# Adapter output stage rebuilt in token-major layout with the residual accumulated on the TensorE, and the adapter matmuls rescheduled

A Trainium2 kernel in raw Bass, reviewed for correctness before it was run.

## The reference

~~~python
import numpy as np
import jax
import jax.numpy as jnp
def _softmax(x, axis=-1):
    return jax.nn.softmax(x, axis=axis)
def _gelu(x):
    return jax.nn.gelu(x, approximate=True)
def _silu(x):
    return jax.nn.silu(x)
def _sigmoid(x):
    return jax.nn.sigmoid(x)
def _layernorm(x, axis=-1, eps=1e-05):
    m = jnp.mean(x, axis=axis, keepdims=True)
    v = jnp.var(x, axis=axis, keepdims=True)
    return (x - m) / jnp.sqrt(v + eps)
def _scatter_add(tgt, idx, src, axis=0):
    return tgt.at[idx].add(src)
def _segment_sum(src, seg, n):
    return jax.ops.segment_sum(src, seg, n)
kernel_name = 'mk_cond_resid_d2_seqx_r4_f5b6bb'
def setup_inputs(seed: int=0):
    np.random.seed(seed)
    _w = jnp.asarray
    def _rec_inputs():
        import jax
        import jax.numpy as jnp
        _rk = jax.random.key(seed)
        x = -0.000125 + 0.9999 * jax.random.normal(jax.random.fold_in(_rk, 1), (16, 256, 256), jnp.float32)
        _lenS = 256 - jax.random.randint(jax.random.fold_in(_rk, 7), (16,), 0, max(1, 256 // 4) + 1, jnp.int32)
        _lenS2 = 256 - jax.random.randint(jax.random.fold_in(_rk, 8), (16,), 0, max(1, 256 // 4) + 1, jnp.int32)
        cond_1024 = -0.00493535 + 1.00056 * jax.random.normal(jax.random.fold_in(_rk, 11), (16, 256), jnp.float32)
        return (x, cond_1024)
    x, cond_1024 = _rec_inputs()
    def _L0_cond_setup():
        import jax, jax.numpy as jnp
        import numpy as np
        import math
        D = 256
        H = 256
        key = jax.random.key(seed)
        k1, k2, k3, k4 = jax.random.split(key, 4)
        x = jax.random.normal(k1, (64, 128, D), dtype=jnp.float32)
        h0 = jax.random.normal(k2, (64, H), dtype=jnp.float32)
        Wx = jax.random.normal(k3, (D, 4 * H), dtype=jnp.float32) / math.sqrt(D)
        Wh = jax.random.normal(k4, (H, 4 * H), dtype=jnp.float32) / math.sqrt(H)
        b = jnp.zeros((4 * H,), dtype=jnp.float32)
        return {'x': x, 'h0': h0, 'Wx': Wx, 'Wh': Wh, 'b': b}
    _L0_cond_all = _L0_cond_setup()
    _L0_cond_in = {k: v for k, v in _L0_cond_all.items() if k in ('Wx', 'Wh', 'b')}
    del _L0_cond_all
    def _L1_cond_setup():
        import jax, jax.numpy as jnp
        import numpy as np
        RANK = 8
        LN_EPS = 1e-05
        key = jax.random.key(seed)
        ks = jax.random.split(key, 8)
        B, T, D = (16, 256, 256)
        A = 256
        I = 256
        OUT = D * RANK * 4
        s = 0.02
        return {'x': jax.random.normal(ks[0], (B, T, D), jnp.float32), 'ada_emb': jax.random.normal(ks[1], (B, A), jnp.float32), 'base_up': jax.random.normal(ks[2], (D, D), jnp.float32) * s, 'base_down': jax.random.normal(ks[3], (D, D), jnp.float32) * s, 'ln_gamma': jnp.ones((A,), jnp.float32), 'ln_beta': jnp.zeros((A,), jnp.float32), 'W1': jax.random.normal(ks[4], (A, I), jnp.float32) / np.sqrt(A), 'bias1': jnp.zeros((I,), jnp.float32), 'W2': jax.random.normal(ks[5], (I, OUT), jnp.float32) / np.sqrt(I), 'bias2': jnp.zeros((OUT,), jnp.float32)}
    _L1_cond_all = _L1_cond_setup()
    _L1_cond_in = {k: v for k, v in _L1_cond_all.items() if k in ('base_up', 'base_down', 'ln_gamma', 'ln_beta', 'W1', 'bias1', 'W2', 'bias2')}
    del _L1_cond_all
    return {'x': x, 'cond_1024': cond_1024, 'L0_cond_Wx': _L0_cond_in['Wx'], 'L0_cond_Wh': _L0_cond_in['Wh'], 'L0_cond_b': _L0_cond_in['b'], 'L1_cond_base_up': _L1_cond_in['base_up'], 'L1_cond_base_down': _L1_cond_in['base_down'], 'L1_cond_ln_gamma': _L1_cond_in['ln_gamma'], 'L1_cond_ln_beta': _L1_cond_in['ln_beta'], 'L1_cond_W1': _L1_cond_in['W1'], 'L1_cond_bias1': _L1_cond_in['bias1'], 'L1_cond_W2': _L1_cond_in['W2'], 'L1_cond_bias2': _L1_cond_in['bias2']}
def reference(x, cond_1024, L0_cond_Wx, L0_cond_Wh, L0_cond_b, L1_cond_base_up, L1_cond_base_down, L1_cond_ln_gamma, L1_cond_ln_beta, L1_cond_W1, L1_cond_bias1, L1_cond_W2, L1_cond_bias2):
    import jax
    import jax.numpy as jnp
    def _L0_cond_ref(x, h0, Wx, Wh, b):
        import jax, jax.numpy as jnp
        import numpy as np
        import math
        D = 256
        H = 256
        xz = jnp.einsum('ntd,dk->ntk', x, Wx) + b
        c0 = jnp.zeros_like(h0)
        def step(carry, xz_t):
            prev_h, prev_c = carry
            z = xz_t + prev_h @ Wh
            ai, af, ao, ag = jnp.split(z, 4, axis=1)
            i = jax.nn.sigmoid(ai)
            f = jax.nn.sigmoid(af)
            o = jax.nn.sigmoid(ao)
            g = jnp.tanh(ag)
            next_c = f * prev_c + i * g
            next_h = o * jnp.tanh(next_c)
            return ((next_h, next_c), next_h)
        _, hs = jax.lax.scan(step, (h0, c0), jnp.swapaxes(xz, 0, 1))
        return jnp.swapaxes(hs, 0, 1)
    def _L1_cond_ref(x, ada_emb, base_up, base_down, ln_gamma, ln_beta, W1, bias1, W2, bias2):
        import jax, jax.numpy as jnp
        import numpy as np
        RANK = 8
        LN_EPS = 1e-05
        B, T, D = x.shape
        R = RANK
        mu = jnp.mean(ada_emb, axis=-1, keepdims=True)
        var = jnp.mean(jnp.square(ada_emb - mu), axis=-1, keepdims=True)
        c = (ada_emb - mu) / jnp.sqrt(var + LN_EPS) * ln_gamma + ln_beta
        h = jax.nn.gelu(c @ W1 + bias1, approximate=False)
        w = h @ W2 + bias2
        a1, b1, a2, b2 = [t.reshape(B, D, R) for t in jnp.split(w, 4, axis=-1)]
        u = jnp.einsum('btd,bdr->btr', x, a2)
        mid = jnp.einsum('btd,dl->btl', x, base_down) + jnp.einsum('btr,blr->btl', u, b2)
        mid = jax.nn.gelu(mid, approximate=False)
        v = jnp.einsum('blr,btl->btr', b1, mid)
        out = jnp.einsum('btl,kl->btk', mid, base_up) + jnp.einsum('bkr,btr->btk', a1, v)
        return x + out
    x = x + _L0_cond_ref(x, cond_1024, L0_cond_Wx, L0_cond_Wh, L0_cond_b)
    x = x + _L1_cond_ref(x, cond_1024, L1_cond_base_up, L1_cond_base_down, L1_cond_ln_gamma, L1_cond_ln_beta, L1_cond_W1, L1_cond_bias1, L1_cond_W2, L1_cond_bias2)
    return x
_drawn_inputs = setup_inputs
def setup_inputs(seed=0):
    import zlib
    import numpy as np
    out = dict(_drawn_inputs(seed))
    spreads = {'L0_cond_b': (0.0, 0.1),
     'L1_cond_ln_gamma': (1.0, 0.2),
     'L1_cond_ln_beta': (0.0, 0.1),
     'L1_cond_bias1': (0.0, 0.1),
     'L1_cond_bias2': (0.0, 0.1)}
    factors = {'L1_cond_base_up': 4.036, 'L1_cond_base_down': 3.93}
    for name, (base, spread) in spreads.items():
        noise = np.random.default_rng([zlib.crc32(name.encode()), seed]).standard_normal(out[name].shape)
        drawn = base * np.exp(spread * noise) if base else spread * noise
        out[name] = jnp.asarray(drawn.astype(out[name].dtype))
    for name, factor in factors.items():
        out[name] = (out[name] * factor).astype(out[name].dtype)
    return out
~~~

## The kernel before

This version passed the check below.

Parts that the change does not touch are left out, as marked.

~~~python
from contextlib import ExitStack
import concourse.bass as bass
from concourse import mybir
F32 = mybir.dt.float32
ALU = mybir.AluOpType
ACT = mybir.ActivationFunctionType
AX = mybir.AxisListType
B, T, D, H = 16, 256, 256, 256
G = 4
P = 128
NQ, NM, C = 4, 2, 32
TB = 8
NBLK = T // TB
RANK = 8
GC = 3 * C
OC = NM * C
ZW = NM * GC + OC
OG = NM
XQ = NQ
XW = G * H // XQ
LN_EPS = 1e-5
QUARTERS = (1, 2, 0, 3)
W_STEPS = 6
EARLY = 3
N_PIECES = 8
PIECES = ((0, 0, 0, 2, 2, 4, 5, 7, 8), (0, 1, 2, 3, 4, 5, 6, 7, 8), (0, 1, 3, 4, 5, 6, 6, 6, 8))
EVACUATE_AT = (1, 3, 5, 7)
N_X = 4
WARM_UP = 4
def lstm_adapter(nc, x, cond, Wx, Wh, b, base_up, base_down, gamma, beta, W1, bias1, W2, bias2, out):
    ctx = ExitStack()
    with ctx:
        def sb(name, shape):
            return ctx.enter_context(nc.sbuf_tensor(name, shape, F32))
        def psum(name):
            return ctx.enter_context(nc.psum_tensor(name, [P, 512], F32))
        def sem(name):
            return ctx.enter_context(nc.semaphore(name))
        ident = sb("ident", [P, P])
        zeros = sb("zeros", [P, P])
        ones = sb("ones", [P, P])
# ... lines 42 to 51 left out
        up_raw = sb("up_raw", [P, NM, D])
        up_t = sb("up_t", [P, 2, D])
        a1_t = sb("a1_t", [P, D])
        b2_t = sb("b2_t", [P, D])
        b1_w = sb("b1_w", [P, 2, P])
# ... lines 57 to 78 left out
        gate_o = sb("gate_o", [P, NM * B])
        prod = [sb(f"prod{m}", [P, 2 * B]) for m in range(NM)]
        h_t = [sb(f"h_t{i}", [P, NM, TB, 32]) for i in range(2)]
        xp = [sb(f"xp{i}", [P, NM, P]) for i in range(2)]
        xp_early = [sb(f"xp_early{i}", [P, NM, P]) for i in range(EARLY)]
        lanes = range(2)
        u_own = [sb(f"u_own{i}", [P, P]) for i in lanes]
        v_own = [sb(f"v_own{i}", [P, P]) for i in lanes]
        act_t = [sb(f"act_t{i}", [P, 2, P]) for i in lanes]
        y_t = [sb(f"y_t{i}", [P, NM, P]) for i in lanes]
        y_nat = [[sb(f"y_nat{lane}_{i}", [P, D]) for i in range(2)] for lane in lanes]
        z_bank = [psum(f"z{m}") for m in range(NM)]
        o_bank = psum("z_o")
        aux = psum("aux")
        out_bank = psum("out_bank")
        x_bank = [psum(f"x_bank{i}") for i in range(2)]
        tanc_bank = psum("tanc")
        tanc = [tanc_bank[:, 0:B], o_bank[:, 2 * OC:2 * OC + B]]
        zt = [z_bank[m][:, GC:2 * GC] for m in range(NM)]
        zt_o = o_bank[:, OC:2 * OC]
        mid_bank, up_bank = (aux, x_bank[0]), (out_bank, x_bank[1])
        consts_made = sem("consts_made")
        zeroed = sem("zeroed")
# ... lines 102 to 105 left out
        b_psum = sem("b_psum")
        b_ready, down_ready = sem("b_ready"), sem("down_ready")
        bits_set = sem("bits_set")
        seeds_zeroed = sem("seeds_zeroed")
# ... lines 110 to 119 left out
        seed_loaded = [sem(f"seed_loaded{i}") for i in range(2)]
        both = range(NM)
        seeded = [sem(f"seeded{m}") for m in both]
        seeded_o, zo_ready, gate_o_ready = sem("seeded_o"), sem("zo_ready"), sem("gate_o_ready")
        z_ready = [sem(f"z_ready{m}") for m in both]
        gates_ready = [sem(f"gates_ready{m}") for m in both]
        prod_ready = [sem(f"prod_ready{m}") for m in both]
        cell_ready = [sem(f"cell_ready{m}") for m in both]
        tanc_ready = [sem(f"tanc_ready{m}") for m in both]
        turned = [sem(f"turned{m}") for m in both]
        turned_o = sem("turned_o")
        ht_ready = [sem(f"ht_ready{m}") for m in both]
        xp_ready = sem("xp_ready")
        u_psum, u_ready = ([sem(f"{n}{i}") for i in lanes] for n in ("u_psum", "u_ready"))
        mid_psum, act_ready = ([sem(f"{n}{i}") for i in lanes] for n in ("mid_psum", "act_ready"))
        v_psum, v_ready = ([sem(f"{n}{i}") for i in lanes] for n in ("v_psum", "v_ready"))
        out_psum, y_ready = ([sem(f"{n}{i}") for i in lanes] for n in ("out_psum", "y_ready"))
        yt_psum, y_copied = ([sem(f"{n}{i}") for i in lanes] for n in ("yt_psum", "y_copied"))
        stored = [[sem(f"stored{lane}_{i}") for i in range(2)] for lane in lanes]
        block = ctx.enter_context(nc.Block())
        def gate_cols(t, gate):
            quadrants = t[:, :].rearrange("p (j n) -> p j n", n=ZW)
            if gate == 2:
                return quadrants[:, :, NM * GC:ZW].rearrange("p j (m c) -> p m j c", c=C)
            place = {0: 0, 1: 1, 3: 2}[gate]
            return quadrants[:, :, 0:NM * GC].rearrange("p j (m g c) -> p g m j c", m=NM, c=C)[:, place]
        class Blk:
            def __init__(self, it, par, shift=0):
                self.k = it * 2 + par + shift
                self.par, self.turn, self.p = self.k % 2, self.k // 2, par
            def plus(self, n):
                return Blk(0, 0, self.k + n)
            def at_least(self, n):
                return self.k >= n
            def exists(self):
                return 0 <= self.k < NBLK
        def schedule(one_block):
            for pair in range(NBLK // 2):
                for par in range(2):
                    one_block(Blk(pair, par), pair < NBLK // 2 - 1)
        class Job:
            def __init__(self, blk, lane):
                self.blk, self.lane = blk, lane
                self.seq = blk.plus(-EARLY) if lane == 0 else blk
                self.xp = xp[blk.par] if lane == 0 else xp_early[blk.k]
        def follower(k):
            return Job(k.plus(-1), 0) if k.at_least(EARLY + 1) else None
        def early(k):
            n = k.k - (NBLK - 2)
            return Job(Blk(0, 0, n), 1) if 0 <= n < EARLY else None
        end = Blk(NBLK // 2, 0)
        last, last_early = follower(end), early(end)
        @block.sync
        def _(sp):
# ... lines 174 to 189 left out
            def store_y(a):
                first = a.blk.k * TB
                sp.wait_ge(y_copied[a.lane], a.seq.k + 1)
                sp.dma_start(out[:, first:first + TB, :], y_nat[a.lane][a.seq.par][:, :])\
                  .then_inc(stored[a.lane][a.seq.par], 16)
            by_half = "(m p) n -> p m n"
            def load_cols(dst, src, lo, src_lo, n, name):
# ... lines 197 to 215 left out
            sp.dma_start(b1_col[:, :], bias1.rearrange("(k p) -> p k", p=P),
                         allow_slow_non_contiguous=True).then_inc(w_loaded["w1"], 16)
            load_cols(up_raw, base_up, 0, 0, D, "up")
            load_w2(QUARTERS[0])
            load_seed(Blk(0, 1))
            load_cols(down_raw, base_down, 0, 0, D, "down")
            def one_block(k, front):
                if k.plus(3).exists():
                    load_x(k.plus(3))
# ... lines 225 to 233 left out
                done = follower(k.plus(-1))
                if done and done.seq.exists():
                    store_y(done)
                if early(k):
                    store_y(early(k))
            schedule(one_block)
            store_y(follower(Blk(NBLK // 2 - 1, 1)))
            store_y(last_early)
            store_y(last)
            for lane, jobs in enumerate((NBLK - EARLY, EARLY)):
                for i in range(2):
                    sp.wait_ge(stored[lane][i], 16 * ((jobs + 1 - i) // 2))
        @block.scalar
        def _(act):
            act.wait_ge(zeroed, 1)
            act.activation(gelu_0[:, :], zeros[0:1, 0:1], ACT.Gelu)
            def evacuate_x(f):
                act.wait_ge(xt_psum, f.k + 1)
                if f.at_least(N_X):
                    act.wait_ge(xp_ready, (f.k - N_X + 1) * 2)
                act.activation(x_t[f.k % N_X][:, :, :],
                               aux[:, 0:NM * P].rearrange("p (m t) -> p m t", m=NM), ACT.Copy,
                               scale=2.0).then_inc(xt_ready, 1)
            def seed_bank(buf, s, m):
                act.activation(z_bank[m][:, 0:GC], seed[buf][:, s, GC * m:GC * (m + 1)], ACT.Copy)\
                   .then_inc(seeded[m], 1)
            def seed_o(buf, s):
                act.activation(o_bank[:, 0:OC], seed[buf][:, s, NM * GC:ZW], ACT.Copy).then_inc(seeded_o, 1)
            def gelu_mid(a):
                act.wait_ge(mid_psum[a.lane], a.seq.k + 1)
                if a.seq.at_least(1):
                    act.wait_ge(out_psum[a.lane], a.seq.k)
                act.activation(act_t[a.lane][:, :, :],
                               mid_bank[a.lane][:, 0:2 * P].rearrange("p (l t) -> p l t", l=2),
                               ACT.Gelu).then_inc(act_ready[a.lane], 1)
            def copy_y(a):
                act.wait_ge(yt_psum[a.lane], a.seq.k + 1)
                if a.seq.at_least(2):
                    act.wait_ge(stored[a.lane][a.seq.par], a.seq.turn * 16)
                act.activation(y_nat[a.lane][a.seq.par][:, :], up_bank[a.lane][:, 0:D], ACT.Copy).then_inc(y_copied[a.lane], 1)
            def make_weights(k, s):
                if k == 0 and s == 3:
                    act.wait_ge(w_loaded["w1"], 32)
                    act.wait_ge(hidden_psum, 1)
                    for i in range(2):
                        act.activation(hid_win[:, i, B:2 * B], aux[:, i * B:(i + 1) * B], ACT.Gelu,
                                       bias=b1_col[:, i:i + 1]).then_inc(hidden_ready, 1)
                if k == 0 and s in (4, 5):
                    act.wait_ge(up_psum, s - 3)
                    act.activation(up_t[:, s - 4, :], out_bank[:, 0:D], ACT.Copy).then_inc(up_ready, 1)
                if k >= 1 and ((k - 1) * TB + s) % W_STEPS == W_STEPS - 1:
                    n = ((k - 1) * TB + s) // W_STEPS
# ... lines 286 to 288 left out
                    if q == 0:
                        ins = act.activation(a1_t[:, :], src, ACT.Copy)
                    elif q == 1:
                        ins = act.activation(w_tmp[:, 0, :], src, ACT.Copy)
                    elif q == 2:
                        ins = act.activation(w_tmp[:, 1, :], src, ACT.Copy, scale=0.5)
                    else:
                        ins = act.activation(b2_t[:, :], src, ACT.Copy)
                    ins.then_inc(w_copied, 1)
# ... lines 298 to 314 left out
            seed_o(0, 0)
            def one_block(k, front):
                a, e, done = follower(k), early(k), follower(k.plus(-1))
                for s in range(TB):
# ... lines 319 to 373 left out
        def _(pe):
            def transpose_x(f, halves):
                if 0 in halves:
                    pe.wait_ge(x_loaded[f.par], (f.turn + 1) * 16)
# ... lines 378 to 381 left out
            def project(f, pieces):
                for i in pieces:
                    q, kc = i // 2, i % 2
                    if i == 0:
                        pe.wait_ge(xt_ready, f.k + 1)
                    if kc == 0 and not f.at_least(1):
                        if q == 0:
                            pe.wait_ge(w_loaded["wx_if"], 16)
# ... lines 390 to 393 left out
                        if q == 3:
                            pe.wait_ge(wx_ready, 1)
                    if kc == 0 and (f.at_least(1) or q >= 2):
                        pe.wait_ge(xz_ready, f.k * XQ + (q - 1))
                    ins = pe.matmul(x_bank[q % 2][:, 0:XW], x_t[f.k % N_X][:, kc, :], wx[:, kc, q * XW:(q + 1) * XW],
# ... lines 399 to 401 left out
            def down_rank(a):
                if a.lane == 0 and a.seq.at_least(1):
                    pe.wait_ge(v_ready[0], a.seq.k)
                pe.wait_ge(wt_ready, 2)
                pe.wait_ge(xp_ready, a.blk.k * 2 + 2)
                for m in both:
                    ins = pe.matmul(mid_bank[a.lane][:, 0:P], a2_w[:, m, :], a.xp[:, m, :],
                                    start=(m == 0), stop=(m == 1))
                ins.then_inc(u_psum[a.lane], 1)
            def down_full(a, parts):
                for i in parts:
                    l, part = divmod(i, 3)
                    if i == 0:
                        pe.wait_ge(w_copied, 4)
                        pe.wait_ge(down_ready, 1)
                        pe.wait_ge(u_ready[a.lane], a.seq.k + 1)
                    cols = slice(l * P, (l + 1) * P)
                    lhs, rhs = ((down[:, part, cols], a.xp[:, part, :]) if part < 2 else
                                (b2_t[:, cols], u_own[a.lane][:, :]))
                    ins = pe.matmul(mid_bank[a.lane][:, cols], lhs, rhs, start=(part == 0), stop=(part == 2))
                    if i == 5:
                        ins.then_inc(mid_psum[a.lane], 1)
            def up_rank(a):
                pe.wait_ge(act_ready[a.lane], a.seq.k + 1)
                for l in range(2):
                    ins = pe.matmul(mid_bank[a.lane][:, 0:P], b1_w[:, l, :], act_t[a.lane][:, l, :],
                                    start=(l == 0), stop=(l == 1))
                ins.then_inc(v_psum[a.lane], 1)
            def up_full(a, parts):
                for i in parts:
                    m, part = divmod(i, 3)
                    if i == 0:
                        if a.seq.at_least(1):
                            pe.wait_ge(y_copied[a.lane], a.seq.k)
                        pe.wait_ge(up_ready, 2)
                        pe.wait_ge(v_ready[a.lane], a.seq.k + 1)
                    cols = slice(m * P, (m + 1) * P)
                    lhs, rhs = ((up_t[:, part, cols], act_t[a.lane][:, part, :]) if part < 2 else
                                (a1_t[:, cols], v_own[a.lane][:, :]))
                    ins = pe.matmul(up_bank[a.lane][:, cols], lhs, rhs, start=(part == 0), stop=(part == 2))
                    if i == 5:
                        ins.then_inc(out_psum[a.lane], 1)
            def transpose_y(a, halves):
                if 0 in halves:
                    pe.wait_ge(y_ready[a.lane], a.seq.k + 1)
                for m in halves:
                    ins = pe.transpose(up_bank[a.lane][:, m * P:(m + 1) * P], y_t[a.lane][:, m, :], ident[:, :])
                if 1 in halves:
                    ins.then_inc(yt_psum[a.lane], 1)
            def make_weights(k, s):
                if k == 0 and s == 2:
                    pe.wait_ge(ln_step, 7)
                    pe.wait_ge(xt_ready, 3)
                    for i in range(2):
                        ins = pe.transpose(aux[:, i * B:(i + 1) * B], c_norm[:, i * P:(i + 1) * P], ident[0:B, 0:B])
                    ins.then_inc(cond_t_psum, 1)
                if k == 0 and s == 3:
                    pe.wait_ge(w_loaded["w1"], 32)
# ... lines 460 to 465 left out
                if k == 0 and s in (4, 5):
                    if s == 4:
                        pe.wait_ge(w_loaded["up"], 16)
                    else:
                        pe.wait_ge(up_ready, 1)
                    for m in both:
                        ins = pe.transpose(out_bank[:, m * P:(m + 1) * P], up_raw[:, m, (s - 4) * P:(s - 3) * P],
                                           ident[:, :])
                    ins.then_inc(up_psum, 1)
                if k >= 1:
                    n, i = divmod((k - 1) * TB + s, W_STEPS)
                    q, odd, part = QUARTERS[n], i // 3, i % 3
                    if n == 0 and i == 0:
                        pe.wait_ge(w_loaded["b2row"], 16)
# ... lines 480 to 497 left out
                if k == 2 and s in (2, 6):
                    n = s // 4
                    pe.wait_ge(w_copied, n + 1)
                    if n == 0:
                        pe.wait_ge(xt_ready, k + 3)
                    else:
                        pe.wait_ge(wt_ready, 1)
                    for i in range(2):
                        ins = pe.transpose(aux[:, i * P:(i + 1) * P], w_tmp[:, n, i * P:(i + 1) * P], ident[:, :])
                    ins.then_inc(wt_psum, 1)
            pe.wait_ge(zeroed, 1)
            for i in range(WARM_UP):
                ins = pe.matmul((*z_bank, o_bank)[i % 3][:, 0:GC], zeros[:, :], zeros[:, 0:GC], start=True, stop=True)
            ins.then_inc(bits_set, 1)
            pe.wait_ge(consts_made, 6)
            transpose_x(Blk(0, 0), both)
            pe.wait_ge(w_loaded["b"], 16)
            for i, bank in enumerate((out_bank, x_bank[1])):
                pe.matmul(bank[:, :], ones[0:1, :], b_row[0:1, i * 2 * H:(i + 1) * 2 * H],
                          start=True, stop=True).then_inc(b_psum, 1)
            project(Blk(0, 0), range(N_PIECES))
            pe.wait_ge(w_loaded["cond"], 16)
            for m in both:
                ins = pe.transpose(out_bank[:, m * B:(m + 1) * B], c_in[:, m * P:(m + 1) * P], ident[0:B, 0:B])
            ins.then_inc(h0_psum, 1)
            transpose_x(Blk(0, 1), both)
            project(Blk(0, 1), range(N_PIECES // 2))
            pe.wait_ge(wh_ready, 1)
            def one_block(k, front):
                a, e, done, f = follower(k), early(k), follower(k.plus(-1)), k.plus(2)
                x_steps = (5, 6) if a else (7, 7)
                pieces = PIECES[2 if a else 1 if k.at_least(1) else 0]
                for s in range(TB):
                    n = k.k * TB + (s + 1)
                    if s > 0:
                        h_prev = h_t[k.par][:, :, s - 1, 0:B]
                    elif k.at_least(1):
                        h_prev = h_t[1 - k.par][:, :, TB - 1, 0:B]
                    else:
                        h_prev = h_first[:, :, 0:B]
                    order = ((0, 0), (1, 0), (0, 1), (1, 1), (0, OG), (1, OG))
                    for i, (kc, m) in enumerate(order):
                        if kc not in [other[0] for other in order[:i]]:
                            pe.wait_ge(ht_ready[kc], n)
                        if kc == 0:
                            pe.wait_ge(seeded_o if m == OG else seeded[m], n)
                        gates_of = wh[:, kc, :].rearrange("p (g u) -> p g u", g=G)
                        for j in range(NQ):
                            rows = slice(32 * j, 32 * j + B)
                            if m == OG:
                                dst = o_bank[rows, 0:OC].rearrange("p (m c) -> p m c", m=NM)
                                rhs = gates_of[:, G - 1, :].rearrange("p (m u) -> p m u", m=NM)[:, :, C * j:C * (j + 1)]
                            else:
                                unit = m * P + C * j
                                dst = z_bank[m][rows, 0:GC].rearrange("p (g c) -> p g c", c=C)
                                rhs = gates_of[:, 0:G - 1, unit:unit + C]
                            ins = pe.matmul(dst, h_prev[:, kc, :], rhs, start=False, stop=(kc == 1),
                                            skip_group_check=True)
                        if kc == 1:
                            ins.then_inc(zo_ready if m == OG else z_ready[m], 1)
                    if s == 0 and done and done.seq.exists():
                        transpose_y(done, (1,))
                    if s == 7 and not front and k.p == 1:
                        pe.wait_ge(v_ready[1], last_early.seq.k)
                        down_rank(last_early)
                    if s in x_steps and k.plus(3).exists():
                        if not k.at_least(1):
                            pe.wait_ge(hidden_ready, 2)
                        if k.at_least(EARLY - 1) and not k.at_least(EARLY):
                            pe.wait_ge(wt_ready, 2)
                        if a and s == x_steps[0]:
                            pe.wait_ge(v_ready[0], a.seq.k + 1)
                        transpose_x(k.plus(3), [m for m in both if x_steps[m] == s])
                    if a:
                        if s == 0:
                            if front:
                                pe.wait_ge(xt_ready, f.k + 1)
                            down_rank(a)
                        if s in (2, 3):
                            down_full(a, range(3 * s - 6, 3 * s - 3))
                        if s == 4:
                            up_rank(a)
                        if s in (5, 6):
                            up_full(a, range(3 * s - 15, 3 * s - 12))
                        if s == 7:
                            transpose_y(a, (0,))
                    if e:
                        if s == 0:
                            pe.wait_ge(xz_ready, NBLK * XQ)
                            down_rank(e)
                        if s in (1, 2):
                            down_full(e, range(0, 5) if s == 1 else range(5, 6))
                        if s == 3:
                            up_rank(e)
                        if s in (4, 5, 6):
                            up_full(e, range(2 * s - 8, 2 * s - 6))
                        if s == 7:
                            transpose_y(e, both)
                    if front:
                        if not k.at_least(1):
                            if s == 0:
                                transpose_x(f, both)
                            if s < 2:
                                project(Blk(0, 1), range(4 + 2 * s, 6 + 2 * s))
                        project(f, range(pieces[s], pieces[s + 1]))
                    if not k.at_least(EARLY + 1):
                        make_weights(k.k, s)
            schedule(one_block)
            transpose_y(follower(Blk(NBLK // 2 - 1, 1)), (1,))
            down_full(last_early, range(0, 4))
            down_rank(last)
            down_full(last_early, range(4, 6))
            down_full(last, range(0, 3))
            up_rank(last_early)
            down_full(last, range(3, 6))
            up_full(last_early, range(0, 3))
            up_rank(last)
            up_full(last_early, range(3, 6))
            up_full(last, range(6))
            transpose_y(last_early, both)
            transpose_y(last, both)
        @block.vector
        def _(dve):
            def evacuate_projection(f, q):
                dve.wait_ge(xz_psum, f.k * XQ + (q + 1))
                if q == 0 and f.at_least(2):
                    dve.wait_ge(seed_loaded[f.par], f.turn * (16 * NQ))
                units = "p (m j c) -> p m j c"
                dve.tensor_tensor(gate_cols(proj[f.par], q), x_bank[q % 2][:, 0:XW].rearrange(units, m=NM, c=C),
                                  b_all[:, q * XW:(q + 1) * XW].rearrange(units, m=NM, c=C), ALU.add)\
                   .then_inc(xz_ready, 1)
            def mask(bank, dst, done):
                dve.tensor_tensor(dst[:, :].rearrange("p (b t) -> p b t", b=B),
                                  bank[:, 0:P].rearrange("p (b t) -> p b t", b=B),
                                  own_row[:, :].unsqueeze(2).to_broadcast([P, B, TB]), ALU.mult).then_inc(done, 1)
            def mask_u(a):
                dve.wait_ge(u_psum[a.lane], a.seq.k + 1)
                mask(mid_bank[a.lane], u_own[a.lane], u_ready[a.lane])
            def mask_v(a):
                dve.wait_ge(v_psum[a.lane], a.seq.k + 1)
                mask(mid_bank[a.lane], v_own[a.lane], v_ready[a.lane])
            def add_residual(a):
                dve.wait_ge(out_psum[a.lane], a.seq.k + 1)
                dve.tensor_tensor(y_t[a.lane][:, :, :], a.xp[:, :, :],
                                  up_bank[a.lane][:, 0:NM * P].rearrange("p (m t) -> p m t", m=NM), ALU.add)\
                   .then_inc(y_ready[a.lane], 1)
            dve.memset(zeros[:, :], 0.0).then_inc(zeroed, 1)
            dve.memset(hid_win[:, :, :], 0.0).then_inc(zeroed, 1)
            for m in both:
                dve.memset(gates[0][m][:, 3 * B:4 * B], 0.0).then_inc(zeroed, 1)
            dve.wait_ge(b_psum, 1)
            dve.tensor_scalar(b_all[:, 0:2 * H], out_bank[:, :], 2.0, None, ALU.mult).then_inc(b_ready, 1)
            dve.wait_ge(b_psum, 2)
            dve.tensor_scalar(b_all[:, 2 * H:3 * H], x_bank[1][:, 0:H], 2.0, None, ALU.mult).then_inc(b_ready, 1)
            dve.tensor_scalar(b_all[:, 3 * H:4 * H], x_bank[1][:, H:2 * H], 4.0, None, ALU.mult).then_inc(b_ready, 1)
            dve.wait_ge(b_ready, 3)
            for q in range(XQ):
                evacuate_projection(Blk(0, 0), q)
            dve.wait_ge(h0_psum, 1)
            for m in both:
                dve.tensor_scalar(h_first[:, m, :], out_bank[:, m * B:(m + 1) * B], 2.0, None, ALU.mult)\
                   .then_inc(ht_ready[m], 1)
# ... lines 660 to 663 left out
            dve.wait_ge(ln_step, 2)
            dve.tensor_scalar(c_mid[:, :], c_in[:, :], c_stat[:, 1:2], None, ALU.add).then_inc(ln_step, 1)
            dve.wait_ge(ln_step, 3)
            dve.tensor_tensor(c_sq[:, :], c_mid[:, :], c_mid[:, :], ALU.mult).then_inc(ln_step, 1)
            dve.wait_ge(ln_step, 4)
            dve.reduce_sum(c_stat[:, 2:3], c_sq[:, :], AX.X).then_inc(ln_step, 1)
            dve.wait_ge(ln_step, 5)
            dve.tensor_scalar(c_stat[:, 3:4], c_stat[:, 2:3], 1.0 / D, LN_EPS, ALU.mult, ALU.add).then_inc(ln_step, 1)
            for q in range(2):
                evacuate_projection(Blk(0, 1), q)
            dve.wait_ge(consts_made, 2)
            dve.reduce_sum(own_row[:, :], ident[:, :].rearrange("p (r b) -> p b r", b=B), AX.X).then_inc(zeroed, 1)
            def turn(m, n):
                dve.wait_ge(z_ready[m], n)
# ... lines 678 to 681 left out
            def cell_products(s, m, n):
                now = gates[s % 2][m]
                dve.wait_ge(gates_ready[m], n)
                dve.scalar_tensor_tensor(prod[m][:, :], now[:, 0:2 * B], 1.0, now[:, 2 * B:4 * B],
                                         ALU.add, ALU.mult).then_inc(prod_ready[m], 1)
            def new_cell(s, m, n):
                dve.wait_ge(prod_ready[m], n)
                dve.scalar_tensor_tensor(gates[(s + 1) % 2][m][:, 3 * B:4 * B], prod[m][:, B:2 * B], 0.5,
                                         prod[m][:, 0:B], ALU.mult, ALU.add).then_inc(cell_ready[m], 1)
            def new_hidden(k, s, m, n):
                if m == 0:
                    dve.wait_ge(gate_o_ready, n)
                dve.wait_ge(tanc_ready[m], n)
                dve.scalar_tensor_tensor(h_t[k.par][:, m, s, 0:B], gate_o[:, B * m:B * (m + 1)], 1.0, tanc[m],
                                         ALU.add, ALU.mult).then_inc(ht_ready[m], 1)
            def make_weights(k, s):
                if k == 0 and s == 0:
# ... lines 699 to 702 left out
                if k == 0 and s == 1:
                    dve.wait_ge(ln_pow, 2)
                    dve.tensor_tensor(c_norm[:, :], c_sq[:, :], c_beta[:, :], ALU.add).then_inc(ln_step, 1)
                if k == 0 and s == 2:
                    dve.wait_ge(cond_t_psum, 1)
                    dve.tensor_copy(c_t[:, :, :], aux[:, 0:2 * B].rearrange("p (k b) -> p k b", k=2))\
                       .then_inc(cond_t_ready, 1)
                if k == 1 and s == 0:
                    dve.wait_ge(w_loaded["down"], 16)
                    dve.tensor_scalar(down[:, :, :], down_raw[:, :, :], 0.5, None, ALU.mult).then_inc(down_ready, 1)
            def one_block(k, front):
                a, e, f = follower(k), early(k), k.plus(2)
                for s in range(TB):
                    n = k.k * TB + (s + 1)
                    if s == 0 and k.at_least(2):
                        dve.wait_ge(xp_ready, k.k * 2 - 2)
                    turn(0, n)
                    turn(1, n)
                    cell_products(s, 0, n)
                    turn_o(n)
                    new_cell(s, 0, n)
                    cell_products(s, 1, n)
                    new_cell(s, 1, n)
                    new_hidden(k, s, 0, n)
                    if s == 7 and not front and k.p == 1:
                        mask_u(last_early)
                    new_hidden(k, s, 1, n)
                    if s == 0 and a:
                        mask_u(a)
                    if s == 0 and e:
                        mask_u(e)
                    if s == 3 and e:
                        mask_v(e)
                    if s == 4 and a:
                        mask_v(a)
                    if s == 6 and a:
                        add_residual(a)
                    if s == 6 and e:
                        add_residual(e)
                    if not k.at_least(1) and s < 2:
                        evacuate_projection(Blk(0, 1), 2 + s)
                    if front and k.at_least(1) and s in EVACUATE_AT:
                        evacuate_projection(f, EVACUATE_AT.index(s))
                    if not k.at_least(1) and s in (2, 5, 6, 7):
                        evacuate_projection(f, max(0, s - 4))
                    if not k.at_least(EARLY + 1):
                        make_weights(k.k, s)
            schedule(one_block)
            mask_u(last)
            mask_v(last_early)
            mask_v(last)
            add_residual(last_early)
            add_residual(last)
        @block.gpsimd
        def _(pool):
            pool.memset(ident[:, :], 0.0).then_inc(consts_made, 1)
            pool.wait_ge(consts_made, 1)
            pool.affine_select(out=ident[:, :], in_=ident[:, :], compare_op=ALU.not_equal, fill=1.0, base=0,
                               pattern=[[-1, P]], channel_multiplier=1).then_inc(consts_made, 1)
            pool.memset(neg_half[:, :], -0.5).then_inc(consts_made, 1)
            pool.memset(one_win[:, :], 0.0).then_inc(consts_made, 1)
            pool.wait_ge(consts_made, 4)
            pool.memset(one_win[:, B:2 * B], 1.0).then_inc(consts_made, 1)
            pool.memset(ones[:, :], 1.0).then_inc(consts_made, 1)
            def add_h(k):
                pool.wait_ge(xt_ready, k.k + 1)
                dst = xp[k.par] if k.at_least(EARLY) else xp_early[k.k]
                if k.at_least(EARLY + 2):
                    pool.wait_ge(y_ready[0], k.k - EARLY - 1)
                for m in both:
                    pool.wait_ge(ht_ready[m], k.k * TB + (TB + 1))
                    tokens = "p (b t) -> p b t"
                    pool.tensor_tensor(dst[:, m, :].rearrange(tokens, b=B),
                                       x_t[k.k % N_X][:, m, :].rearrange(tokens, b=B),
                                       h_t[k.par][:, m, :, 0:B].rearrange("p t b -> p b t"), ALU.add)\
                        .then_inc(xp_ready, 1)
            pool.dma_start(b2_row[:, :, :], bias2.rearrange("(a q n) -> a q n", a=1, q=4)).then_inc(w_loaded["b2row"], 16)
            for i in range(2):
                pool.memset(seed[i][:, :, :], 0.0).then_inc(seeds_zeroed, 1)
            pool.wait_ge(ln_step, 6)
            pool.tensor_tensor(c_stat[:, 4:5], c_stat[:, 3:4], neg_half[:, :], ALU.pow).then_inc(ln_pow, 1)
            def one_block(k, front):
                add_h(k)
            schedule(one_block)
_INS = ["x", "cond_1024", "L0_cond_Wx", "L0_cond_Wh", "L0_cond_b", "L1_cond_base_up", "L1_cond_base_down",
        "L1_cond_ln_gamma", "L1_cond_ln_beta", "L1_cond_W1", "L1_cond_bias1", "L1_cond_W2", "L1_cond_bias2"]
def kernel(**inputs):
# ... lines 790 to 792 left out
    from concourse.bass_utils import run_bass_kernel_spmd as _run
    nc = _bacc.Bacc("TRN2", target_bir_lowering=False, num_devices=1)
    arrays, args = {}, []
    for name in _INS:
        a = _np.ascontiguousarray(inputs[name])
        arrays[f"in_{name}"] = a
        args.append(nc.dram_tensor(f"in_{name}", a.shape, _mybir.dt.from_np(a.dtype), kind="ExternalInput").ap())
    args.append(nc.dram_tensor("out_0", (B, T, D), F32, kind="ExternalOutput").ap())
# ... lines 801 to 804 left out
~~~

## The change

The adapter's second half is to produce each block's output directly as tokens by features, so the final transposes, the residual add on the VectorE and the `y_t` buffers disappear. The residual `xp` enters the PSUM sum through an identity matmul, beside the `up_t` and `a1_t` products. The pieces that do not need `u`, `v` or the GELU result are issued earlier and spread over the recurrence steps, with each wait placed at the piece that consumes the value. The semaphores `out_psum`, `y_ready` and `yt_psum` collapse into one `y_psum` per lane.

~~~diff
--- before.py
+++ after.py
@@ -22,9 +22,10 @@
 QUARTERS = (1, 2, 0, 3)
 W_STEPS = 6
 EARLY = 3
 N_PIECES = 8
-PIECES = ((0, 0, 0, 2, 2, 4, 5, 7, 8), (0, 1, 2, 3, 4, 5, 6, 7, 8), (0, 1, 3, 4, 5, 6, 6, 6, 8))
+PIECES = ((0, 0, 0, 2, 2, 4, 5, 7, 8), (0, 1, 2, 3, 4, 5, 6, 7, 8), (0, 1, 2, 3, 4, 5, 6, 7, 8))
+UP_ORDER = (("x0", "x1", "l0", "l1", "v"), ("l0", "l1", "v", "x0", "x1"))
 EVACUATE_AT = (1, 3, 5, 7)
 N_X = 4
 WARM_UP = 4
 def lstm_adapter(nc, x, cond, Wx, Wh, b, base_up, base_down, gamma, beta, W1, bias1, W2, bias2, out):
@@ -84,9 +85,8 @@
         lanes = range(2)
         u_own = [sb(f"u_own{i}", [P, P]) for i in lanes]
         v_own = [sb(f"v_own{i}", [P, P]) for i in lanes]
         act_t = [sb(f"act_t{i}", [P, 2, P]) for i in lanes]
-        y_t = [sb(f"y_t{i}", [P, NM, P]) for i in lanes]
         y_nat = [[sb(f"y_nat{lane}_{i}", [P, D]) for i in range(2)] for lane in lanes]
         z_bank = [psum(f"z{m}") for m in range(NM)]
         o_bank = psum("z_o")
         aux = psum("aux")
@@ -132,10 +132,9 @@
         xp_ready = sem("xp_ready")
         u_psum, u_ready = ([sem(f"{n}{i}") for i in lanes] for n in ("u_psum", "u_ready"))
         mid_psum, act_ready = ([sem(f"{n}{i}") for i in lanes] for n in ("mid_psum", "act_ready"))
         v_psum, v_ready = ([sem(f"{n}{i}") for i in lanes] for n in ("v_psum", "v_ready"))
-        out_psum, y_ready = ([sem(f"{n}{i}") for i in lanes] for n in ("out_psum", "y_ready"))
-        yt_psum, y_copied = ([sem(f"{n}{i}") for i in lanes] for n in ("yt_psum", "y_copied"))
+        y_psum, y_copied = ([sem(f"{n}{i}") for i in lanes] for n in ("y_psum", "y_copied"))
         stored = [[sem(f"stored{lane}_{i}") for i in range(2)] for lane in lanes]
         block = ctx.enter_context(nc.Block())
         def gate_cols(t, gate):
             quadrants = t[:, :].rearrange("p (j n) -> p j n", n=ZW)
@@ -261,14 +260,14 @@
                 act.activation(o_bank[:, 0:OC], seed[buf][:, s, NM * GC:ZW], ACT.Copy).then_inc(seeded_o, 1)
             def gelu_mid(a):
                 act.wait_ge(mid_psum[a.lane], a.seq.k + 1)
                 if a.seq.at_least(1):
-                    act.wait_ge(out_psum[a.lane], a.seq.k)
+                    act.wait_ge(y_psum[a.lane], a.seq.k)
                 act.activation(act_t[a.lane][:, :, :],
                                mid_bank[a.lane][:, 0:2 * P].rearrange("p (l t) -> p l t", l=2),
                                ACT.Gelu).then_inc(act_ready[a.lane], 1)
             def copy_y(a):
-                act.wait_ge(yt_psum[a.lane], a.seq.k + 1)
+                act.wait_ge(y_psum[a.lane], a.seq.k + 1)
                 if a.seq.at_least(2):
                     act.wait_ge(stored[a.lane][a.seq.par], a.seq.turn * 16)
                 act.activation(y_nat[a.lane][a.seq.par][:, :], up_bank[a.lane][:, 0:D], ACT.Copy).then_inc(y_copied[a.lane], 1)
             def make_weights(k, s):
@@ -411,10 +410,11 @@
             def down_full(a, parts):
                 for i in parts:
                     l, part = divmod(i, 3)
                     if i == 0:
+                        pe.wait_ge(down_ready, 1)
+                    if i == 2:
                         pe.wait_ge(w_copied, 4)
-                        pe.wait_ge(down_ready, 1)
                         pe.wait_ge(u_ready[a.lane], a.seq.k + 1)
                     cols = slice(l * P, (l + 1) * P)
                     lhs, rhs = ((down[:, part, cols], a.xp[:, part, :]) if part < 2 else
                                 (b2_t[:, cols], u_own[a.lane][:, :]))
@@ -427,28 +427,29 @@
                     ins = pe.matmul(mid_bank[a.lane][:, 0:P], b1_w[:, l, :], act_t[a.lane][:, l, :],
                                     start=(l == 0), stop=(l == 1))
                 ins.then_inc(v_psum[a.lane], 1)
             def up_full(a, parts):
+                y = up_bank[a.lane]
                 for i in parts:
-                    m, part = divmod(i, 3)
-                    if i == 0:
-                        if a.seq.at_least(1):
-                            pe.wait_ge(y_copied[a.lane], a.seq.k)
+                    if i == 0 and a.seq.at_least(1):
+                        pe.wait_ge(y_copied[a.lane], a.seq.k)
+                    part = UP_ORDER[a.lane][i]
+                    if part in ("x0", "x1"):
+                        m = int(part[1])
+                        ins = pe.matmul(y[:, m * P:(m + 1) * P], a.xp[:, m, :], ident[:, :], start=(a.lane == 0),
+                                        stop=(i == 4), skip_group_check=True)
+                    elif part == "v":
+                        pe.wait_ge(v_ready[a.lane], a.seq.k + 1)
+                        ins = pe.matmul(y[:, 0:D], v_own[a.lane][:, :], a1_t[:, :], start=False, stop=(i == 4),
+                                        skip_group_check=True)
+                    else:
+                        l = int(part[1])
                         pe.wait_ge(up_ready, 2)
-                        pe.wait_ge(v_ready[a.lane], a.seq.k + 1)
-                    cols = slice(m * P, (m + 1) * P)
-                    lhs, rhs = ((up_t[:, part, cols], act_t[a.lane][:, part, :]) if part < 2 else
-                                (a1_t[:, cols], v_own[a.lane][:, :]))
-                    ins = pe.matmul(up_bank[a.lane][:, cols], lhs, rhs, start=(part == 0), stop=(part == 2))
-                    if i == 5:
-                        ins.then_inc(out_psum[a.lane], 1)
-            def transpose_y(a, halves):
-                if 0 in halves:
-                    pe.wait_ge(y_ready[a.lane], a.seq.k + 1)
-                for m in halves:
-                    ins = pe.transpose(up_bank[a.lane][:, m * P:(m + 1) * P], y_t[a.lane][:, m, :], ident[:, :])
-                if 1 in halves:
-                    ins.then_inc(yt_psum[a.lane], 1)
+                        pe.wait_ge(act_ready[a.lane], a.seq.k + 1)
+                        ins = pe.matmul(y[:, 0:D], act_t[a.lane][:, l, :], up_t[:, l, :],
+                                        start=(a.lane == 1 and l == 0), stop=False, skip_group_check=True)
+                    if i == 4:
+                        ins.then_inc(y_psum[a.lane], 1)
             def make_weights(k, s):
                 if k == 0 and s == 2:
                     pe.wait_ge(ln_step, 7)
                     pe.wait_ge(xt_ready, 3)
@@ -523,9 +524,9 @@
             transpose_x(Blk(0, 1), both)
             project(Blk(0, 1), range(N_PIECES // 2))
             pe.wait_ge(wh_ready, 1)
             def one_block(k, front):
-                a, e, done, f = follower(k), early(k), follower(k.plus(-1)), k.plus(2)
+                a, e, f = follower(k), early(k), k.plus(2)
                 x_steps = (5, 6) if a else (7, 7)
                 pieces = PIECES[2 if a else 1 if k.at_least(1) else 0]
                 for s in range(TB):
                     n = k.k * TB + (s + 1)
@@ -554,11 +555,9 @@
                             ins = pe.matmul(dst, h_prev[:, kc, :], rhs, start=False, stop=(kc == 1),
                                             skip_group_check=True)
                         if kc == 1:
                             ins.then_inc(zo_ready if m == OG else z_ready[m], 1)
-                    if s == 0 and done and done.seq.exists():
-                        transpose_y(done, (1,))
-                    if s == 7 and not front and k.p == 1:
+                    if s == 6 and not front and k.p == 1:
                         pe.wait_ge(v_ready[1], last_early.seq.k)
                         down_rank(last_early)
                     if s in x_steps and k.plus(3).exists():
                         if not k.at_least(1):
@@ -572,28 +571,26 @@
                         if s == 0:
                             if front:
                                 pe.wait_ge(xt_ready, f.k + 1)
                             down_rank(a)
-                        if s in (2, 3):
-                            down_full(a, range(3 * s - 6, 3 * s - 3))
+                        if s in (1, 2, 3):
+                            down_full(a, range(2 * s - 2, 2 * s))
                         if s == 4:
                             up_rank(a)
-                        if s in (5, 6):
-                            up_full(a, range(3 * s - 15, 3 * s - 12))
-                        if s == 7:
-                            transpose_y(a, (0,))
+                        if s >= 3:
+                            up_full(a, (s - 3,))
                     if e:
                         if s == 0:
                             pe.wait_ge(xz_ready, NBLK * XQ)
                             down_rank(e)
                         if s in (1, 2):
-                            down_full(e, range(0, 5) if s == 1 else range(5, 6))
+                            down_full(e, range(3 * s - 3, 3 * s))
                         if s == 3:
                             up_rank(e)
                         if s in (4, 5, 6):
-                            up_full(e, range(2 * s - 8, 2 * s - 6))
+                            up_full(e, (s - 4,))
                         if s == 7:
-                            transpose_y(e, both)
+                            up_full(e, (3, 4))
                     if front:
                         if not k.at_least(1):
                             if s == 0:
                                 transpose_x(f, both)
@@ -602,21 +599,18 @@
                         project(f, range(pieces[s], pieces[s + 1]))
                     if not k.at_least(EARLY + 1):
                         make_weights(k.k, s)
             schedule(one_block)
-            transpose_y(follower(Blk(NBLK // 2 - 1, 1)), (1,))
-            down_full(last_early, range(0, 4))
+            down_full(last_early, range(6))
             down_rank(last)
-            down_full(last_early, range(4, 6))
-            down_full(last, range(0, 3))
+            down_full(last, (0, 1, 3, 4))
             up_rank(last_early)
-            down_full(last, range(3, 6))
-            up_full(last_early, range(0, 3))
+            down_full(last, (2, 5))
+            up_full(last, (0, 1))
+            up_full(last_early, (0, 1))
             up_rank(last)
-            up_full(last_early, range(3, 6))
-            up_full(last, range(6))
-            transpose_y(last_early, both)
-            transpose_y(last, both)
+            up_full(last_early, (2, 3, 4))
+            up_full(last, (2, 3, 4))
         @block.vector
         def _(dve):
             def evacuate_projection(f, q):
                 dve.wait_ge(xz_psum, f.k * XQ + (q + 1))
@@ -635,13 +629,8 @@
                 mask(mid_bank[a.lane], u_own[a.lane], u_ready[a.lane])
             def mask_v(a):
                 dve.wait_ge(v_psum[a.lane], a.seq.k + 1)
                 mask(mid_bank[a.lane], v_own[a.lane], v_ready[a.lane])
-            def add_residual(a):
-                dve.wait_ge(out_psum[a.lane], a.seq.k + 1)
-                dve.tensor_tensor(y_t[a.lane][:, :, :], a.xp[:, :, :],
-                                  up_bank[a.lane][:, 0:NM * P].rearrange("p (m t) -> p m t", m=NM), ALU.add)\
-                   .then_inc(y_ready[a.lane], 1)
             dve.memset(zeros[:, :], 0.0).then_inc(zeroed, 1)
             dve.memset(hid_win[:, :, :], 0.0).then_inc(zeroed, 1)
             for m in both:
                 dve.memset(gates[0][m][:, 3 * B:4 * B], 0.0).then_inc(zeroed, 1)
@@ -723,23 +712,19 @@
                     new_cell(s, 0, n)
                     cell_products(s, 1, n)
                     new_cell(s, 1, n)
                     new_hidden(k, s, 0, n)
-                    if s == 7 and not front and k.p == 1:
+                    new_hidden(k, s, 1, n)
+                    if s == 6 and not front and k.p == 1:
                         mask_u(last_early)
-                    new_hidden(k, s, 1, n)
                     if s == 0 and a:
                         mask_u(a)
                     if s == 0 and e:
                         mask_u(e)
                     if s == 3 and e:
                         mask_v(e)
                     if s == 4 and a:
                         mask_v(a)
-                    if s == 6 and a:
-                        add_residual(a)
-                    if s == 6 and e:
-                        add_residual(e)
                     if not k.at_least(1) and s < 2:
                         evacuate_projection(Blk(0, 1), 2 + s)
                     if front and k.at_least(1) and s in EVACUATE_AT:
                         evacuate_projection(f, EVACUATE_AT.index(s))
@@ -750,10 +735,8 @@
             schedule(one_block)
             mask_u(last)
             mask_v(last_early)
             mask_v(last)
-            add_residual(last_early)
-            add_residual(last)
         @block.gpsimd
         def _(pool):
             pool.memset(ident[:, :], 0.0).then_inc(consts_made, 1)
             pool.wait_ge(consts_made, 1)
@@ -767,9 +750,9 @@
             def add_h(k):
                 pool.wait_ge(xt_ready, k.k + 1)
                 dst = xp[k.par] if k.at_least(EARLY) else xp_early[k.k]
                 if k.at_least(EARLY + 2):
-                    pool.wait_ge(y_ready[0], k.k - EARLY - 1)
+                    pool.wait_ge(y_psum[0], k.k - EARLY - 1)
                 for m in both:
                     pool.wait_ge(ht_ready[m], k.k * TB + (TB + 1))
                     tokens = "p (b t) -> p b t"
                     pool.tensor_tensor(dst[:, m, :].rearrange(tokens, b=B),
~~~

## The check

The check is the build for the chip, then a run in the instruction-level simulator with its race detector on. The run must end, and the outputs must be finite and agree with the reference within bounds. The ways it can end:

A. it passes
B. a data race: two accesses to the same memory (SBUF, PSUM or DRAM) that nothing orders, a PSUM bank conflict among them
C. a semaphore race: a wait that different increments can meet, or an increment or clear that is not ordered with a wait and can change what the wait sees
D. deadlock or hang: instructions wait on each other for ever, whether the build finds the cycle, the simulator stops, or the run times out
E. NaN or inf turns up in an output or on the way
F. wrong values: finite, but they differ from the reference by more than the check allows
G. a read of memory that was never written or still holds another tile's data, or an access out of bounds
H. the build refuses the kernel: no space, an operand or instruction that the hardware rules do not allow, or a check of the builder such as low-precision accumulation
I. the chip stops the program with an error

## The review, before the run

**Algebra and shapes: safe.** `act_t[:, l, :]` against `up_t[:, l, :]`, `v_own` against `a1_t`, and `xp[:, m, :]` against `ident` all give tokens by features. `xp` holds 2(x+h), which is the residual the reference needs. Each output is at most 256 fp32 columns, inside one bank.

**First 128 columns of `mid_bank`: not ordered.**
- `down_rank` writes u into `mid_bank[a.lane][:, 0:P]`. The VectorE reads those columns in `mask_u`, which then increments `u_ready`.
- `down_full` with i=0 overwrites the same columns with `start=True`. Formerly it first waited on `u_ready`. Now i=0 waits only on `down_ready`, and `pe.wait_ge(u_ready[a.lane], a.seq.k + 1)` sits at i=2. That protects the read of `u_own` but not the overwrite of u in PSUM.
- First trip, k=4: `down_rank(a)` runs at s=0. On the VectorE, `mask_u(a)` follows `new_hidden(k, 0, 1, n)`. At s=1 the TensorE issues i=0 and i=1.
- Before that, the TensorE has waited for `ht_ready` at 34. The `new_hidden` calls of s=0 supply that count, and they precede `mask_u`. The `seeded` waits cannot depend on `mask_u`: their seeds follow nothing on the VectorE later than the previous step's `new_hidden` calls, which precede it. `down_ready` dates from k=1.
- So nothing orders the VectorE read of `aux[:, 0:128]` before the TensorE write. The recurrence matmuls probably give `mask_u` enough time, but timing is not an ordering.
- Lane 1 has the same gap at k=30 and 31 in `x_bank[0]`, and the tail repeats it. `down_full(last, (0, 1, 3, 4))` directly follows `down_rank(last)`, so there even the timing margin is thin.

**Written bits in `out_bank`, lane 0: wrong.**
- The order is x0, x1, l0, l1, v, and both x0 and x1 have `start=(a.lane == 0)`, that is True.
- The Trainium skill's PSUM page says a starting matmul clears the written bits of the whole 2 KiB bank in the quadrants it touches. x1 therefore clears the bits x0 set on columns 0:128.
- l0 then overwrites columns 0:128 and accumulates on 128:256. The residual of the first 128 features is lost in every lane-0 job, 29 of 32 blocks. `skip_group_check=True` silences any group check here.
- Lane 1 is sound: l0 starts over all 256 columns and everything later accumulates.

**Written bits in the tail.** `down_full(last, (0, 1, 3, 4))` starts l=1 at i=3 while l=0 is still open in the same bank. i=2 then overwrites l=0's partial sum. This call has no `skip_group_check`, so a group check could also object. In the main loop the order 0..5 closes each group first.

**Semaphore counts: safe.**
- `y_psum` rises once per job, at i=4. `gelu_mid` waits for `seq.k`, so the previous job's reads of `act_t` are finished.
- `copy_y` waits for `seq.k + 1`.
- `add_h(k)` waits for k-4. The last reader of that `xp` slot is the job with seq k-5, whose completion makes the count k-4.
- `last_early` at s=6 of k=31 needs `v_ready[1]` at 2, and the s=3 masks of k=30 and 31 supply it.

**Hang: unlikely.** `up_full` now asks for `y_copied` at s=3 instead of s=5. This needs the ScalarE's `copy_y(done)` no later than its own step 3. That call is not shown, but its old producer ran at s=0.

**Other reuse: safe.** `w_copied` is awaited at s=2, before `up_full` touches `out_bank` at s=3. `v_own` is rewritten only after a later `up_rank`, which follows the earlier `up_full` on the TensorE.

**Least trust:** the `u_ready` wait moved to i=2 in `down_full`. It first goes wrong at k=4, s=1, before lane 0's first `up_full` and long before any output comparison. If the detector let it through, the lost x0 residual would show as wrong values.

A 3%, B 66%, C 1%, D 3%, E 1%, F 21%, G 1%, H 3%, I 1%

Forecast: B

## The result

The version failed with a data race.

~~~text
PsumBankConflict: PSUM bank conflict (core 0): PE WRITE(aux) and the earlier DVE READ(aux) both use PSUM bank 3, partitions 0-31, and nothing orders them: the earlier instruction is DVE instruction #342 and engine PE is only synchronized with DVE instructions through #341. Two engines may not access one 2048-byte PSUM bank within the same 32-partition quadrant at the same time, reads included and whether or not their bytes overlap (here partitions 0-127 on DVE and 0-127 on PE): the bank is one single-ported RAM per partition and the hardware does not arbitrate. On trn2 the NEFF runs to completion and NRT reports TRAINIUM_NC_ERROR_TYPE_PSUM_COLLISION (NRT_EXEC_COMPLETED_WITH_ERR, code 1004), a colliding read can return corrupted data and a colliding Activation or DVE write is mostly dropped; measured for every pairing of a PE write, an Activation read or write and a DVE read or write in one block, clean across quadrants and across banks. Order the two with a semaphore wait, or put them on different banks. (neuron-cc's scheduler fences such pairs, in a pass concourse does not run; Tile serializes the accesses to each PSUM bank.)
Prior Instruction I-14889 : DVE TensorTensor wait:S[u_psum0]>=1 out=[dt.float32@u_own0_set:[[128, 128], [1, 128]]] in=[dt.float32@aux_set:[[512, 128], [1, 128]], dt.float32@own_row_set:[[16, 128], [1, 16], [0, 8]]] op=AluOpType.mult  update:S[u_ready0]++1
Current Instruction I-6382 :  PE Matmult wait:S[down_ready]>=1 out=[dt.float32@aux_set:[[512, 128], [1, 128]]] in=[dt.float32@xp1_set:[[256, 128], [1, 128]], dt.float32@down_set:[[512, 128], [1, 128]]] start_tensor_calc=True stop_tensor_calc=False tile_size=(128, 128) tile_position=(0, 0) 
~~~

## The repair

A later version passed the same check. Against the failing version:

~~~diff
--- before.py
+++ after.py
@@ -405,21 +405,20 @@
                 pe.wait_ge(xp_ready, a.blk.k * 2 + 2)
                 for m in both:
                     ins = pe.matmul(mid_bank[a.lane][:, 0:P], a2_w[:, m, :], a.xp[:, m, :],
                                     start=(m == 0), stop=(m == 1))
                 ins.then_inc(u_psum[a.lane], 1)
             def down_full(a, parts):
                 for i in parts:
                     l, part = divmod(i, 3)
                     if i == 0:
+                        pe.wait_ge(w_copied, 4)
                         pe.wait_ge(down_ready, 1)
-                    if i == 2:
-                        pe.wait_ge(w_copied, 4)
                         pe.wait_ge(u_ready[a.lane], a.seq.k + 1)
                     cols = slice(l * P, (l + 1) * P)
                     lhs, rhs = ((down[:, part, cols], a.xp[:, part, :]) if part < 2 else
                                 (b2_t[:, cols], u_own[a.lane][:, :]))
                     ins = pe.matmul(mid_bank[a.lane][:, cols], lhs, rhs, start=(part == 0), stop=(part == 2))
                     if i == 5:
                         ins.then_inc(mid_psum[a.lane], 1)
             def up_rank(a):
                 pe.wait_ge(act_ready[a.lane], a.seq.k + 1)
@@ -596,25 +595,24 @@
                                 transpose_x(f, both)
                             if s < 2:
                                 project(Blk(0, 1), range(4 + 2 * s, 6 + 2 * s))
                         project(f, range(pieces[s], pieces[s + 1]))
                     if not k.at_least(EARLY + 1):
                         make_weights(k.k, s)
             schedule(one_block)
             down_full(last_early, range(6))
             down_rank(last)
-            down_full(last, (0, 1, 3, 4))
             up_rank(last_early)
-            down_full(last, (2, 5))
+            down_full(last, range(6))
             up_full(last, (0, 1))
-            up_full(last_early, (0, 1))
+            up_full(last_early, (0,))
             up_rank(last)
-            up_full(last_early, (2, 3, 4))
+            up_full(last_early, (1, 2, 3, 4))
             up_full(last, (2, 3, 4))
         @block.vector
         def _(dve):
             def evacuate_projection(f, q):
                 dve.wait_ge(xz_psum, f.k * XQ + (q + 1))
                 if q == 0 and f.at_least(2):
                     dve.wait_ge(seed_loaded[f.par], f.turn * (16 * NQ))
                 units = "p (m j c) -> p m j c"
                 dve.tensor_tensor(gate_cols(proj[f.par], q), x_bank[q % 2][:, 0:XW].rearrange(units, m=NM, c=C),
~~~

## Which parts matter

Each of these was run through the same check:

- only the part of the repair at lines 605 to 611 (from `down_full(last, (0, 1, 3, 4))`) of the failing version: failed with a data race, as before

## Why

**The fault.** Two uses of columns 0:128 of `mid_bank[a.lane]` matter here. `down_rank` puts u there, `mask_u` on the VectorE copies it into `u_own`, and `down_full` then overwrites the same columns with its first piece, a matmul with `start=True`.

Before the change, `down_full` waited at `i == 0` for `w_copied`, `down_ready` and `pe.wait_ge(u_ready[a.lane], a.seq.k + 1)`. The change left only `pe.wait_ge(down_ready, 1)` there and moved the `u_ready` wait to `if i == 2:`. Piece 2 is the first that reads `u_own`, so the operand stayed protected. Pieces 0 and 1 overwrite the bank that `mask_u` reads, and they lost their protection.

**How the message arises.** The VectorE instruction carries `wait:S[u_psum0]>=1`. `mask_u` waits for `a.seq.k + 1`, so this is the lane-0 job with seq 0. That is block 3, handled at k=4, and `xp[blk.par]` is then `xp1`, which the message also names.

At s=0 the TensorE runs `down_rank(a)`. On the VectorE, `new_hidden(k, s, 1, n)` comes directly before `mask_u(a)`. At s=1 the recurrence matmuls wait for `ht_ready` at n = 4·8 + 2 = 34. One increment comes from `h_first`, 32 from blocks 0 to 3 and one from s=0, so the wait covers `new_hidden` and stops one instruction short of `mask_u`. This fits "only synchronized with DVE instructions through #341" with the reader at #342.

The TensorE then issues piece 0. Its only printed wait is `S[down_ready]>=1`, which was met during k=1. Bank 3 is `aux`, the fourth PSUM tensor allocated.

**The repair.** The line that removes the reported race is the return of `pe.wait_ge(u_ready[a.lane], a.seq.k + 1)` to `i == 0`. `u_ready` is incremented by the `mask_u` instruction itself, so the overwrite now follows the end of the read. The TensorE's program order covers the later pieces. This is a cure and silences nothing. It serves lane 1 and the tail as well, since all of them go through `down_full`.

Moving `w_copied` back to `i == 0` has no part in this race: it orders reads of copied weights, not the read of u.

The tail hunk (lines 605 to 611), run alone, failed with a data race as before, so it does not cure the fault. The main loop at k=4 is untouched by it. The other hunk alone was not run. By reading, it orders `down_full(last, (0, 1, 3, 4))` after `mask_u(last)` too, so the tail changes look unnecessary for this race. For this race alone, the smallest change would be to move the one `u_ready` line to `i == 0` (not run); it would leave the tail's interleaved pieces, named below, as they were.

**Not settled.**
- The one report printed is from k=4, so nothing shown judges the old tail. There, piece 3 starts l=1 while l=0 is still open in the same bank.
- `up_full` in lane 0 starts both x0 and x1 in `out_bank`. The review predicted a lost residual. The repaired version keeps those lines and passes, so a lost residual did not show as wrong values in this check.
- The Trainium skill's PSUM page says, as measured on trn2, that a starting matmul clears the bits of the whole bank in its quadrants. If `start=True` sets that flag, x1 would make l0 overwrite x0's columns on a chip, in the repaired version too. The pass shows only agreement within bounds, and no chip run is shown.

## On a chip

If the two accesses overlapped in time, it would do harm: the tool message and the Trainium skill's PSUM page both say a TensorE write beside a VectorE read in one bank and quadrant raises `PSUM_COLLISION` (status 1004) and can return wrong data to the reader. The code also shows an unordered overwrite of the very columns `mask_u` reads, so u could be replaced before it is masked. Whether the accesses would in fact overlap depends on timing, which no run shows.

## The review in hindsight

The review was right in both letter and place. The deciding step was to ask what the moved wait protected: "That protects the read of `u_own` but not the overwrite of u in PSUM." It then counted the nearest other ordering, `ht_ready` at 34, and found that it ends at the instruction before `mask_u`. The tool's #341 against #342 agrees with that count, and the predicted place, k=4 and s=1, fits the `u_psum0` value.

One warning was not borne out by the check. The review called the written bits in `out_bank` "wrong" and said the residual of 128 features "is lost in every lane-0 job". The repaired version leaves `start=(a.lane == 0)` on x0 and x1 unchanged and passes the same check. The step taken without checking was from a lost residual to wrong values beyond the check's bounds. The pass shows only that the outputs agree with the reference within bounds; F was given 21%.

The remark on pieces 0, 1, 3, 4 in the tail was never tested, because the repair rewrote that call.

## What to carry to other kernels

When a wait is moved later, to the instruction that consumes a value, list everything the wait ordered. A "copied out" semaphore guards the read of the copy and also the reuse of the buffer it was copied from. For a PSUM bank, look at the first TensorE write after a VectorE or ScalarE read, and check whether the semaphore awaited is raised by that read instruction itself on completion. An increment on a later instruction needs its own argument, and one on a nop does not show that the read has ended unless a drain or a wait that covers the read comes before it. An instruction just before the reader in program order is not enough, however many matmuls lie between.
